# Loading three of each column block's ten transposed adjacency units from DRAM instead of turning them on the tensor engine, with the staging slots split between natural and transposed tiles

A Trainium2 kernel in raw Bass, reviewed for correctness before it was run.

## The reference

~~~python
import numpy as np
import jax
import jax.numpy as jnp
def _softmax(x, axis=-1):
    return jax.nn.softmax(x, axis=axis)
def _gelu(x):
    return jax.nn.gelu(x, approximate=True)
def _silu(x):
    return jax.nn.silu(x)
def _sigmoid(x):
    return jax.nn.sigmoid(x)
def _layernorm(x, axis=-1, eps=1e-05):
    m = jnp.mean(x, axis=axis, keepdims=True)
    v = jnp.var(x, axis=axis, keepdims=True)
    return (x - m) / jnp.sqrt(v + eps)
def _scatter_add(tgt, idx, src, axis=0):
    return tgt.at[idx].add(src)
def _segment_sum(src, seg, n):
    return jax.ops.segment_sum(src, seg, n)
kernel_name = 'mk_adj_preln_d2_adj_r2_517814'
def setup_inputs(seed: int=0):
    np.random.seed(seed)
    _w = jnp.asarray
    def _rec_inputs():
        import jax
        import jax.numpy as jnp
        _gk = jax.random.key(seed)
        x = 0.0001732 + 1 * jax.random.normal(jax.random.fold_in(_gk, 1), (5120, 64), jnp.float32)
        _a = jax.random.bernoulli(jax.random.fold_in(_gk, 2), 0.0015625, (5120, 5120))
        _af = _a.astype(jnp.float32)
        _af = _af * jax.random.uniform(jax.random.fold_in(_gk, 3), (5120, 5120), jnp.float32, 0.05, 0.02)
        adj = _af
        return (x, adj)
    x, adj = _rec_inputs()
    def _L0_gnn_setup():
        import jax, jax.numpy as jnp
        import numpy as np
        N_USERS = 2048
        N_ITEMS = 3072
        EMB = 64
        LN_EPS = 1e-05
        key = jax.random.key(seed)
        ks = jax.random.split(key, 10)
        N = N_USERS + N_ITEMS
        ego = jax.random.normal(ks[0], (N, EMB), jnp.float32)
        adj = (jax.random.uniform(ks[1], (N, N), jnp.float32) < 0.01).astype(jnp.float32) * 0.02
        xav = float(np.sqrt(6.0 / (EMB + EMB)))
        W_u = jax.random.uniform(ks[2], (EMB, EMB), jnp.float32, -xav, xav)
        W_i = jax.random.uniform(ks[3], (EMB, EMB), jnp.float32, -xav, xav)
        diag_u = jax.random.uniform(ks[4], (N_USERS,), jnp.float32, 0.99, 1.01)
        diag_i = jax.random.uniform(ks[5], (N_ITEMS,), jnp.float32, 0.99, 1.01)
        par_u = jax.random.uniform(ks[6], (2,), jnp.float32, 0.0, 0.99)
        par_i = jax.random.uniform(ks[7], (2,), jnp.float32, 0.0, 0.99)
        ln_gamma = jnp.ones((EMB,), jnp.float32)
        ln_beta = jnp.zeros((EMB,), jnp.float32)
        return {'ego_embeddings': ego, 'adj': adj, 'W_u': W_u, 'diag_u': diag_u, 'par_u': par_u, 'W_i': W_i, 'diag_i': diag_i, 'par_i': par_i, 'ln_gamma': ln_gamma, 'ln_beta': ln_beta}
    _L0_gnn_all = _L0_gnn_setup()
    _L0_gnn_in = {k: v for k, v in _L0_gnn_all.items() if k in ('W_u', 'diag_u', 'par_u', 'W_i', 'diag_i', 'par_i', 'ln_gamma', 'ln_beta')}
    del _L0_gnn_all
    def _L1_gnn_setup():
        import jax, jax.numpy as jnp
        import numpy as np
        N = 8192
        F = 64
        O = 64
        key = jax.random.key(seed)
        k1, k2, k3 = jax.random.split(key, 3)
        features = jax.random.normal(k1, (N, F), dtype=jnp.float32)
        adj = jax.random.uniform(k2, (N, N), dtype=jnp.float32)
        W = jax.random.normal(k3, (O, 2 * F), dtype=jnp.float32)
        return {'features': features, 'adj': adj, 'W': W}
    _L1_gnn_all = _L1_gnn_setup()
    _L1_gnn_in = {k: v for k, v in _L1_gnn_all.items() if k in ('W',)}
    del _L1_gnn_all
    return {'x': x, 'adj': adj, 'L0_gnn_W_u': _L0_gnn_in['W_u'], 'L0_gnn_diag_u': _L0_gnn_in['diag_u'], 'L0_gnn_par_u': _L0_gnn_in['par_u'], 'L0_gnn_W_i': _L0_gnn_in['W_i'], 'L0_gnn_diag_i': _L0_gnn_in['diag_i'], 'L0_gnn_par_i': _L0_gnn_in['par_i'], 'L0_gnn_ln_gamma': _L0_gnn_in['ln_gamma'], 'L0_gnn_ln_beta': _L0_gnn_in['ln_beta'], 'L1_gnn_W': _L1_gnn_in['W']}
def reference(x, adj, L0_gnn_W_u, L0_gnn_diag_u, L0_gnn_par_u, L0_gnn_W_i, L0_gnn_diag_i, L0_gnn_par_i, L0_gnn_ln_gamma, L0_gnn_ln_beta, L1_gnn_W):
    import jax
    import jax.numpy as jnp
    def _L0_gnn_ref(ego_embeddings, adj, W_u, diag_u, par_u, W_i, diag_i, par_i, ln_gamma, ln_beta):
        import jax, jax.numpy as jnp
        import numpy as np
        N_USERS = 2048
        N_ITEMS = 3072
        EMB = 64
        LN_EPS = 1e-05
        nu = diag_u.shape[0]
        res = ego_embeddings
        ego_u = ego_embeddings[:nu]
        ego_i = ego_embeddings[nu:]
        u = par_u[0] * par_u[1] * (diag_u[:, None] * ego_u @ W_u) + ego_u
        i = par_i[0] * par_i[1] * (diag_i[:, None] * ego_i @ W_i) + ego_i
        e = jnp.concatenate([u, i], axis=0)
        h = adj @ (adj.T @ e)
        mu = jnp.mean(h, axis=-1, keepdims=True)
        var = jnp.var(h, axis=-1, keepdims=True)
        out = (h - mu) * jax.lax.rsqrt(var + LN_EPS) * ln_gamma + ln_beta + res
        return out
    def _L1_gnn_ref(features, adj, W):
        import jax, jax.numpy as jnp
        import numpy as np
        N = 8192
        F = 64
        O = 64
        deg = jnp.sum(adj, axis=1, keepdims=True)
        neigh = adj @ features / (deg + 1.0)
        data = jnp.concatenate([features, neigh], axis=-1)
        return data @ W.T
    h = jnp.maximum(_layernorm(x, axis=-1), 0.0)
    x = x + _L0_gnn_ref(h, adj, L0_gnn_W_u, L0_gnn_diag_u, L0_gnn_par_u, L0_gnn_W_i, L0_gnn_diag_i, L0_gnn_par_i, L0_gnn_ln_gamma, L0_gnn_ln_beta)
    h = jnp.maximum(_layernorm(x, axis=-1), 0.0)
    x = x + _L1_gnn_ref(h, adj, L1_gnn_W)
    return x
_drawn_inputs = setup_inputs
def setup_inputs(seed=0):
    import zlib
    import numpy as np
    out = dict(_drawn_inputs(seed))
    spreads = {'L0_gnn_ln_gamma': (1.0, 0.2), 'L0_gnn_ln_beta': (0.0, 0.1)}
    factors = {}
    for name, (base, spread) in spreads.items():
        noise = np.random.default_rng([zlib.crc32(name.encode()), seed]).standard_normal(out[name].shape)
        drawn = base * np.exp(spread * noise) if base else spread * noise
        out[name] = jnp.asarray(drawn.astype(out[name].dtype))
    for name, factor in factors.items():
        out[name] = (out[name] * factor).astype(out[name].dtype)
    return out
~~~

## The kernel before

This version passed the check below.

~~~python
from contextlib import ExitStack
import concourse.bass as bass
from concourse import mybir
F32 = mybir.dt.float32
F32R = mybir.dt.float32r
BF16 = mybir.dt.bfloat16
ALU = mybir.AluOpType
ACT = mybir.ActivationFunctionType
AX = mybir.AxisListType
P = 128
N = 5120
D = 64
EPS = 1e-5
NT = N // P
BANK = 512
W = 256
CB = W // P
NB = N // W
Y = BANK // P
NU = NT // Y
SLOTS = 10
G = BANK // D
NG = NT // G
UT = 2048 // P
WUI = 0
WBD = WUI + 4 * D
DIAG = WBD + 4 * D
PAR = DIAG + NT
GAM = PAR + 4
BET = GAM + D
SMALL = BET + D
IN_PSUM = [0, 2, 4, 6]
IN_SBUF = [g for g in range(NU) if g not in IN_PSUM]
NS = len(IN_SBUF)
RES = NB - 1
BU = NB - 1
assert NU % SLOTS == 0 and NB % SLOTS == 0 and NU % 2 == 0 and BU % 2 == 1
def build(nc, x, units, units_T, small, out):
    with ExitStack() as ctx:
        def sb(name, shape, dt=F32):
            return ctx.enter_context(nc.sbuf_tensor(name, shape, dt))
        def sem(name):
            return ctx.enter_context(nc.semaphore(name))
        kept = sb("kept", [P, 2, CB, N], F32R)
        nat = sb("nat", [P, SLOTS, Y * W])
        ring = sb("ring", [P, 4, 2, BANK], F32R)
        eg = sb("eg", [P, NT, 2, D], F32R)
        hT = sb("hT", [P, N])
        xr = sb("xr", [P, NT, D])
        tT = sb("tT", [P, W])
        th = sb("th", [P, CB, 2, D], F32R)
        yT = sb("yT", [P, BANK])
        ident = sb("ident", [P, P])
        twoid = sb("twoid", [P, D])
        zeros = sb("zeros", [P, BANK], BF16)
        degp = sb("degp", [P, NT, NB])
        rdeg = sb("rdeg", [P, 3, NT])
        coef = sb("coef", [P, NT])
        parp = sb("parp", [P, 2])
        sm = sb("sm", [P, SMALL])
        eps = sb("eps", [P, 1])
        first = sb("first", [P, 1])
        fb = sb("fb", [P, 2, G, D])
        fT = sb("fT", [P, G // 2, P])
        st = sb("st", [P, 4, G, 6])
        mv = sb("mv", [P, 4, G, 2])
        sd = sb("sd", [P, 4, G])
        rs = sb("rs", [P, 4, G])
        nm = sb("nm", [P, 2, G])
        wui = sm[:, WUI:WBD].rearrange("p (w h d) -> p w h d", w=2, h=2)
        wbd = sm[:, WBD:DIAG].rearrange("p (h m) -> p h m", h=2)
        par = sm[:, PAR:GAM].rearrange("p (w n) -> p w n", w=2)
        gam, bet = sm[:, GAM:BET], sm[:, BET:SMALL]
        h0 = hT[:, 0:NT * D].rearrange("p (k d) -> p k d", d=D)
        hn = hT[:].rearrange("p (c q) -> p c q", c=NG)[:, :, 0:G * D]
        hn = hn.rearrange("p c (y d) -> p c y d", d=D)
        ps = ctx.enter_context(nc.psum_tensor("ps", [P, 8 * BANK], F32))
        ACC, TB, TR = 4, 5, 6
        YG, HB, FB = 2, 5, 7
        BACC, BFIN = 0, 6
        def bank(b, n=BANK):
            return ps[:, b * BANK:b * BANK + n]
        def tiles(b, n=G):
            return bank(b, n * D).rearrange("p (y d) -> p y d", d=D)
        yg = ps[:, YG * BANK:(YG + 2) * BANK].rearrange("p (y m d) -> p y m d", m=2, d=D)
        x_landed = [sem(f"x_landed{g}") for g in range(NG)]
        small_landed = sem("small_landed")
        landed = [sem(f"landed{s}") for s in range(SLOTS)]
        stored = sem("stored")
        consts = sem("consts")
        vec = sem("vec")
        pool_own = sem("pool_own")
        h0_var = sem("h0_var")
        h0_sd = sem("h0_sd")
        h0_ready = sem("h0_ready")
        h0_T = sem("h0_T")
        h0T_ready = sem("h0T_ready")
        hw_done = sem("hw_done")
        ef_ready = sem("ef_ready")
        eh_ready = sem("eh_ready")
        e_ready = sem("e_ready")
        xrb_ready = sem("xrb_ready")
        nat_h = sem("nat_h")
        nat_l = sem("nat_l")
        t_summed = sem("t_summed")
        t_copied = sem("t_copied")
        t_turned = sem("t_turned")
        t_high = sem("t_high")
        t_ready = sem("t_ready")
        h_summed = sem("h_summed")
        h_added = sem("h_added")
        h_copied = sem("h_copied")
        piece_T = sem("piece_T")
        piece_h = [sem(f"piece_h{c}") for c in range(CB)]
        piece_l = sem("piece_l")
        h_turned = sem("h_turned")
        hn_var = sem("hn_var")
        hn_sd = sem("hn_sd")
        h_centred = sem("h_centred")
        x2_ready = sem("x2_ready")
        x2_var = sem("x2_var")
        x2_sd = sem("x2_sd")
        x2_rs = sem("x2_rs")
        f_ready = sem("f_ready")
        f_T = sem("f_T")
        fT_ready = sem("fT_ready")
        y_done = sem("y_done")
        gh_ready = sem("gh_ready")
        g_ready = sem("g_ready")
        b_h = sem("b_h")
        b_l = [sem(f"b_l{c}") for c in range(CB)]
        b_used = sem("b_used")
        y_summed = sem("y_summed")
        y_copied = sem("y_copied")
        y_turned = sem("y_turned")
        y_scaled = sem("y_scaled")
        final = sem("final")
        block = ctx.enter_context(nc.Block())
        def landed_a(i, g):
            return (i * (NU // SLOTS) + g // SLOTS + 1) * 16
        def landed_b(r, u):
            per = NB // SLOTS - (u % SLOTS == SLOTS - 1)
            return (NB * NU // SLOTS + r * per + u // SLOTS + 1) * 16
        def rows_of(dram, n):
            return dram[n * P:(n + 1) * P, :] if isinstance(n, int) else dram[bass.ds(n * P, P), :]
        def parts(u, c):
            return ring[:, u % 2 * CB + c]
        def b_units(s):
            us = [u for u in range((s - 2) * 4, (s - 1) * 4) if 0 <= u < BU]
            return [us[n:n + 1] for n in range(4)]
        def h_units(s):
            return range(Y + 4 * s, min(Y + 4 * s + 4, NU))
        def row_groups(engine, steps):
            with engine.Fori(0, (NU - 2) // 2) as m:
                steps(2 * m + 1, 1)
                steps(2 * m + 2, 0)
            steps(NU - 1, 1)
        @block.sync
        def _(sp):
            def load_x(g):
                sp.dma_start(xr[:, g * G:(g + 1) * G, :], x[:, g * G:(g + 1) * G, :]).then_inc(x_landed[g], 16)
            def load_a(i, g):
                if not (isinstance(i, int) and i == 0 and g < SLOTS):
                    sp.wait_ge(piece_T, (i * NU + g - SLOTS + 1) * CB)
                sp.dma_start(nat[:, g % SLOTS], rows_of(units, i * NU + g)).then_inc(landed[g % SLOTS], 16)
            def load_b(r, u):
                if isinstance(r, int) and r == 0 and u < SLOTS:
                    sp.wait_ge(piece_T, (NB * NU + u - SLOTS + 1) * CB)
                else:
                    back = SLOTS if u >= SLOTS else BU if u == SLOTS - 1 else BU - SLOTS
                    for c in range(CB):
                        sp.wait_ge(b_l[c], r * BU + u - back + 1)
                sp.dma_start(nat[:, u % SLOTS], rows_of(units_T, r * BU + u)).then_inc(landed[u % SLOTS], 16)
            load_x(0)
            sp.dma_start(sm[:], small).then_inc(small_landed, 16)
            load_a(0, 0)
            load_x(1)
            load_a(0, 1)
            load_x(2)
            load_a(0, 2)
            load_x(3)
            load_a(0, 3)
            load_x(4)
            for g in range(4, NU):
                load_a(0, g)
            with sp.Fori(1, NB) as i:
                for g in range(NU):
                    load_a(i, g)
            for u in range(BU):
                load_b(0, u)
            with sp.Fori(1, NU) as r:
                for u in range(BU):
                    load_b(r, u)
        @block.gpsimd
        def _(pool):
            nc.gpsimd.memset(ident[:], 0.0).then_inc(pool_own, 1)
            nc.gpsimd.memset(twoid[:], 0.0).then_inc(pool_own, 1)
            nc.gpsimd.memset(zeros[:], 0.0).then_inc(consts, 1)
            nc.gpsimd.memset(eps[:], EPS).then_inc(consts, 1)
            pool.wait_ge(pool_own, 2)
            nc.gpsimd.affine_select(out=ident[:], in_=ident[:], compare_op=ALU.not_equal, fill=1.0, base=0,
                                    pattern=[[-1, P]], channel_multiplier=1).then_inc(consts, 1)
            nc.gpsimd.affine_select(out=twoid[:], in_=twoid[:], compare_op=ALU.not_equal, fill=1.0, base=0,
                                    pattern=[[-1, D]], channel_multiplier=1).then_inc(pool_own, 1)
            pool.wait_ge(pool_own, 3)
            nc.gpsimd.affine_select(out=twoid[:], in_=twoid[:], compare_op=ALU.not_equal, fill=1.0, base=-D,
                                    pattern=[[-1, D]], channel_multiplier=1).then_inc(consts, 1)
            own = 3
            def low(i, g):
                for p in range(2):
                    pool.wait_ge(nat_h, (i * NU + g) * 2 + p + 1)
                    a = (2 * g + p) % 4
                    nc.gpsimd.tensor_tensor(ring[:, a, 1, :],
                                            nat[:, g % SLOTS, p * BANK:(p + 1) * BANK],
                                            ring[:, a, 0, :].bitcast(F32),
                                            ALU.subtract).then_inc(nat_l, 1)
            low(0, 0)
            low(0, 1)
            for n in range(2, 2 * NU):
                low(n // NU, n % NU)
            with pool.Fori(2, NB) as i:
                for g in range(NU):
                    low(i, g)
            pool.wait_ge(xrb_ready, NG)
            pool.wait_ge(small_landed, 16)
            def b_low(u):
                pool.wait_ge(b_h, u * CB + 2)
                nc.gpsimd.tensor_tensor(parts(u, 1)[:, 1, :], nat[:, u % SLOTS, BANK:2 * BANK],
                                        parts(u, 1)[:, 0, :].bitcast(F32), ALU.subtract).then_inc(b_l[1], 1)
            for s in range(NG + 2):
                first, *others = b_units(s)
                for u in first:
                    b_low(u)
                if s < NG:
                    ks = slice(s * G, s * G + G)
                    pool.wait_ge(h_centred, s + 1)
                    nc.gpsimd.tensor_tensor(hn[:, s], hn[:, s], rs[:, s % 2, :].unsqueeze(2).to_broadcast([P, G, D]),
                                            ALU.mult).then_inc(pool_own, 1)
                    pool.wait_ge(pool_own, own + 1)
                    nc.gpsimd.tensor_tensor(hn[:, s], hn[:, s], gam.unsqueeze(1).to_broadcast([P, G, D]),
                                            ALU.mult).then_inc(pool_own, 1)
                    own += 2
                    pool.wait_ge(pool_own, own)
                    nc.gpsimd.tensor_tensor(xr[:, ks, :], xr[:, ks, :], hn[:, s], ALU.add).then_inc(x2_ready, 1)
                for us in others:
                    for u in us:
                        b_low(u)
        @block.tensor
        def _(pe):
            pe.wait_ge(consts, 4)
            pe.wait_ge(small_landed, 16)
            def h0_turn(g):
                pe.wait_ge(h0_ready, g + 1)
                if g >= 1:
                    pe.wait_ge(h0T_ready, g)
                for y in range(G // 2):
                    mm = nc.tensor.transpose(bank(2)[:, y * P:(y + 1) * P], h0[:, g * G + 2 * y:g * G + 2 * y + 2, :],
                                             ident[:])
                mm.then_inc(h0_T, 1)
            def h0_w(g):
                pe.wait_ge(h0T_ready, g + 1)
                if g >= 1:
                    pe.wait_ge(ef_ready, g)
                who = 0 if g * G < UT else 1
                for y in range(G):
                    mm = nc.tensor.matmul(bank(3)[:, y * D:(y + 1) * D], fT[:, y // 2, :], wui[:, who, y % 2, :],
                                          start=True, stop=True)
                mm.then_inc(hw_done, 1)
            def sum_t(i, g):
                n = i * NU + g
                if g == 0 and not (isinstance(i, int) and i == 0):
                    pe.wait_ge(t_copied, i)
                for y in range(Y):
                    if y % 2 == 0:
                        pe.wait_ge(nat_l, n * 2 + y // 2 + 1)
                    a = (2 * g + y // 2) % 4
                    for s in range(2):
                        mm = nc.tensor.matmul(bank(TB, W), eg[:, g * Y + y, :, :], ring[:, a, s, (y % 2) * W:(y % 2 + 1) * W],
                                              start=(g == 0 and y == 0 and s == 0),
                                              stop=(g == NU - 1 and y == Y - 1 and s == 1), skip_group_check=True)
                mm.then_inc(t_summed, 1)
            def turn_t(i):
                pe.wait_ge(t_copied, i + 1)
                if not (isinstance(i, int) and i == 0):
                    pe.wait_ge(h_added, i * NS)
                for c in range(CB):
                    mm = nc.tensor.matmul(bank(ACC)[:, c * D:(c + 1) * D], tT[:, c * P:(c + 1) * P], twoid[:],
                                          start=True, stop=True)
                mm.then_inc(t_turned, 1)
            def sum_h(i, g):
                n = i * NU + g
                pe.wait_ge(piece_l, (n + 1) * CB)
                if g == 0:
                    pe.wait_ge(t_ready, i + 1)
                if g in IN_PSUM:
                    to = bank(IN_PSUM.index(g))
                else:
                    to = bank(ACC)
                    if IN_SBUF.index(g) > 0:
                        pe.wait_ge(h_added, i * NS + IN_SBUF.index(g))
                for c in range(CB):
                    for s in range(2):
                        mm = nc.tensor.matmul(to, th[:, c, :, :], kept[:, s, c, g * BANK:(g + 1) * BANK],
                                              start=(g in IN_SBUF and c == 0 and s == 0),
                                              stop=(g in IN_SBUF and c == CB - 1 and s == 1), skip_group_check=True)
                mm.then_inc(h_summed, 1)
            def turn_unit(i, g):
                n = i * NU + g
                for c in range(CB):
                    if not (isinstance(i, int) and n == 0):
                        pe.wait_ge(piece_l, (n - 1) * CB + c + 1)
                    for y in range(Y):
                        mm = nc.tensor.transpose(bank(TR + c)[:, y * P:(y + 1) * P],
                                                 nat[:, g % SLOTS, y * W + c * P:y * W + (c + 1) * P], ident[:])
                    mm.then_inc(piece_T, 1)
            def block_steps(i):
                for g in range(NU):
                    sum_t(i, g)
                    if g == 0:
                        turn_unit(i, g)
                        sum_h(i - 1, g)
                    else:
                        sum_h(i - 1, g)
                        turn_unit(i, g)
                turn_t(i)
            for g in range(2):
                h0_turn(g)
                h0_w(g)
            for k in range(NG):
                pe.wait_ge(e_ready, k + 1)
                sum_t(0, 2 * k)
                if k + 2 < NG:
                    h0_turn(k + 2)
                turn_unit(0, 2 * k)
                if k + 2 < NG:
                    h0_w(k + 2)
                sum_t(0, 2 * k + 1)
                turn_unit(0, 2 * k + 1)
            turn_t(0)
            pe.wait_ge(ef_ready, NG)
            for b in range(len(IN_PSUM)):
                nc.tensor.matmul(bank(b), zeros[:, 0:P], zeros[:], start=True, stop=False, skip_group_check=True)
            with pe.Fori(1, NB) as i:
                block_steps(i)
            def turn_h(c):
                units = range((c + 1) * G // Y)
                pe.wait_ge(h_copied, len([g for g in units if g in IN_PSUM]))
                pe.wait_ge(h_added, (NB - 1) * NS + len([g for g in units if g in IN_SBUF]))
                if c >= 2:
                    pe.wait_ge(h_centred, c - 1)
                elif c == 1:
                    pe.wait_ge(piece_l, NB * NU * CB)
                for y in range(G):
                    k = c * G + y
                    mm = nc.tensor.matmul(bank(HB + c % 2)[:, y * D:(y + 1) * D], hT[:, k * P:(k + 1) * P], twoid[:],
                                          start=True, stop=True)
                mm.then_inc(h_turned, 1)
            def f_turn(c):
                pe.wait_ge(f_ready, c + 1)
                if c >= 1:
                    pe.wait_ge(fT_ready, c)
                for y in range(G // 2):
                    mm = nc.tensor.transpose(bank(FB)[:, y * P:(y + 1) * P], fb[:, c % 2, 2 * y:2 * y + 2, :], ident[:])
                mm.then_inc(f_T, 1)
            def f_w(c):
                pe.wait_ge(fT_ready, c + 1)
                if c >= 1:
                    pe.wait_ge(g_ready, c)
                else:
                    pe.wait_ge(h_copied, len(IN_PSUM))
                for y in range(G):
                    mm = nc.tensor.matmul(ps[:, YG * BANK + y * P:YG * BANK + (y + 1) * P], fT[:, y // 2, :],
                                          wbd[:, y % 2, :], start=True, stop=True)
                mm.then_inc(y_done, 1)
            def b_sum(r, u, odd=0):
                for c in range(CB):
                    pe.wait_ge(b_l[c], r * BU + u + 1)
                    for s in range(2):
                        mm = nc.tensor.matmul(bank(BACC + odd), eg[:, u * CB + c, :, :], parts(u + odd, c)[:, s, :],
                                              start=(u == 0 and c == 0 and s == 0), stop=False,
                                              skip_group_check=True)
                    mm.then_inc(b_used, 1)
            def b_kept(r, odd=0):
                for c in range(CB):
                    for s in range(2):
                        rows = slice(r * BANK, (r + 1) * BANK) if isinstance(r, int) else bass.ds(r * BANK, BANK)
                        mm = nc.tensor.matmul(bank(BACC + odd), eg[:, RES * CB + c, :, :], kept[:, s, c, rows],
                                              start=False, stop=(c == CB - 1 and s == 1), skip_group_check=True)
                mm.then_inc(y_summed, 1)
            def b_finish(r):
                pe.wait_ge(y_copied, r + 1)
                if not (isinstance(r, int) and r == 0):
                    pe.wait_ge(y_scaled, r)
                for y in range(Y):
                    mm = nc.tensor.matmul(bank(BFIN)[:, y * D:(y + 1) * D], yT[:, y * P:(y + 1) * P], twoid[:],
                                          start=True, stop=True)
                mm.then_inc(y_turned, 1)
            for g in range(Y):
                sum_h(NB - 1, g)
            turn_h(0)
            turn_h(1)
            for s in range(NG + 2):
                b = b_units(s)
                if b[0]:
                    pe.wait_ge(g_ready, s - 1)
                for u in b[0]:
                    b_sum(0, u)
                for g in h_units(s):
                    sum_h(NB - 1, g)
                if 0 <= s - 1 < NG:
                    f_turn(s - 1)
                if s + 2 < NG:
                    turn_h(s + 2)
                if 0 <= s - 1 < NG:
                    f_w(s - 1)
                for u in b[1] + b[2] + b[3]:
                    b_sum(0, u)
            b_kept(0)
            def group_steps(r, odd):
                for u in range(BU):
                    b_sum(r, u, odd)
                    if u == 3:
                        b_finish(r - 1)
                b_kept(r, odd)
            row_groups(pe, group_steps)
            b_finish(NU - 1)
        @block.scalar
        def _(act):
            act.wait_ge(consts, 4)
            def h0_std(g):
                act.wait_ge(h0_var, g + 1)
                nc.scalar.activation(sd[:, g % 2, :], mv[:, g % 2, :, 1], ACT.Sqrt, bias=eps[:]).then_inc(h0_sd, 1)
            def h0T_copy(g):
                act.wait_ge(h0_T, g + 1)
                if g >= 1:
                    act.wait_ge(hw_done, g)
                nc.scalar.copy(fT[:], bank(2).rearrange("p (y r) -> p y r", r=P)).then_inc(h0T_ready, 1)
            def e_high(g):
                act.wait_ge(ef_ready, g + 1)
                nc.scalar.copy(eg[:, g * G:(g + 1) * G, 0, :], fb[:, g % 2, :, :]).then_inc(eh_ready, 1)
            def high(i, g):
                act.wait_ge(landed[g % SLOTS], landed_a(i, g))
                if not (isinstance(i, int) and i == 0 and g < 2):
                    act.wait_ge(t_summed, i * NU + g - 1)
                for y in range(Y):
                    a = (2 * g + y // 2) % 4
                    ins = nc.scalar.activation(ring[:, a, 0, (y % 2) * W:(y % 2 + 1) * W], nat[:, g % SLOTS, y * W:(y + 1) * W],
                                               ACT.Copy, accum_out=degp[:, g * Y + y, bass.ds(i, 1)])
                    if y % 2 == 1:
                        ins.then_inc(nat_h, 1)
            def keep_high(i, g):
                if g == 0 and not (isinstance(i, int) and i == 0):
                    act.wait_ge(h_summed, (i - 1) * NU + 1)
                for c in range(0 if isinstance(i, int) and i == 0 else 1, CB):
                    act.wait_ge(piece_T, (i * NU + g) * CB + c + 1)
                    nc.scalar.copy(kept[:, 0, c, g * BANK:(g + 1) * BANK], bank(TR + c)).then_inc(piece_h[c], 1)
            def copy_t(i):
                act.wait_ge(t_summed, (i + 1) * NU)
                if not (isinstance(i, int) and i == 0):
                    act.wait_ge(t_turned, i)
                nc.scalar.copy(tT[:], bank(TB, W)).then_inc(t_copied, 1)
            def t_split(i):
                act.wait_ge(t_turned, i + 1)
                nc.scalar.copy(th[:, :, 0, :], tiles(ACC, CB)).then_inc(t_high, 1)
            def block_steps(i, more=True):
                for g in range(NU):
                    if g == NU - 1:
                        copy_t(i)
                    if g < NU - 2:
                        high(i, g + 2)
                    elif more:
                        high(i + 1, g + 2 - NU)
                    keep_high(i, g)
                t_split(i)
            nc.scalar.activation(first[:], eps[:], ACT.Sqrt)
            h0_std(0)
            h0_std(1)
            h0T_copy(0)
            high(0, 0)
            h0_std(2)
            high(0, 1)
            h0T_copy(1)
            e_high(0)
            e_high(1)
            h0_std(3)
            for k in range(NG):
                if k + 2 < NG:
                    h0T_copy(k + 2)
                for g in (2 * k, 2 * k + 1):
                    if g == NU - 1:
                        copy_t(0)
                    high(*((0, g + 2) if g < NU - 2 else (1, g + 2 - NU)))
                    keep_high(0, g)
                    if g % 2 == 0 and 1 <= k < NG - 3:
                        h0_std(k + 3)
                if k + 2 < NG:
                    e_high(k + 2)
            t_split(0)
            with act.Fori(1, NB - 1) as i:
                block_steps(i)
            block_steps(NB - 1, more=False)
            def copy_h(g):
                act.wait_ge(h_summed, (NB - 1) * NU + g + 1)
                nc.scalar.copy(hT[:, g * BANK:(g + 1) * BANK], bank(IN_PSUM.index(g))).then_inc(h_copied, 1)
            def std(c, which, have, give):
                act.wait_ge(have, c + 1)
                nc.scalar.activation(sd[:, which, :], mv[:, which, :, 1], ACT.Sqrt, bias=eps[:]).then_inc(give, 1)
            def b_high(r, u, odd=0):
                act.wait_ge(landed[u % SLOTS], landed_b(r, u))
                if isinstance(r, int) and r == 0 and u < 2:
                    act.wait_ge(t_summed, NB * NU)
                for c in range(CB):
                    if not (isinstance(r, int) and r == 0 and u < 2):
                        act.wait_ge(b_used, (r * BU + u - 2) * CB + c + 1)
                    nc.scalar.copy(parts(u + odd, c)[:, 0, :], nat[:, u % SLOTS, c * BANK:(c + 1) * BANK]
                                   ).then_inc(b_h, 1)
            def make_f(c):
                act.wait_ge(x2_rs, c + 1)
                if c >= 2:
                    act.wait_ge(f_T, c - 1)
                for y in range(G):
                    a = nc.scalar.activation(fb[:, c % 2, y, :], xr[:, c * G + y, :], ACT.Relu,
                                             bias=nm[:, c % 2, y:y + 1], scale=rs[:, 2 + c % 2, y:y + 1])
                a.then_inc(f_ready, 1)
            for g in range(Y):
                if g in IN_PSUM:
                    copy_h(g)
            std(0, 0, hn_var, hn_sd)
            for s in range(NG + 2):
                b = b_units(s)
                for u in b[0]:
                    b_high(0, u)
                if 0 <= s - 1 < NG:
                    make_f(s - 1)
                for g in h_units(s):
                    if g in IN_PSUM:
                        copy_h(g)
                for u in b[1]:
                    b_high(0, u)
                if s + 1 < NG:
                    std(s + 1, (s + 1) % 2, hn_var, hn_sd)
                if 0 <= s - 1 < NG:
                    act.wait_ge(f_T, s)
                    if s > 1:
                        act.wait_ge(y_done, s - 1)
                    nc.scalar.copy(fT[:], bank(FB).rearrange("p (y r) -> p y r", r=P)).then_inc(fT_ready, 1)
                for u in b[2]:
                    b_high(0, u)
                if s < NG:
                    std(s, 2 + s % 2, x2_var, x2_sd)
                if 0 <= s - 1 < NG:
                    act.wait_ge(y_done, s)
                    nc.scalar.copy(eg[:, (s - 1) * G:s * G, 0, :], yg[:, :, 1, :]).then_inc(gh_ready, 1)
                for u in b[3]:
                    b_high(0, u)
            def copy_y(r, odd):
                act.wait_ge(y_summed, r + 1)
                if not (isinstance(r, int) and r == 0):
                    act.wait_ge(y_turned, r)
                nc.scalar.copy(yT[:], bank(BACC + odd)).then_inc(y_copied, 1)
            def store(r):
                act.wait_ge(final, r + 1)
                ks = slice(r * Y, (r + 1) * Y) if isinstance(r, int) else bass.ds(r * Y, Y)
                act.dma_start(out[:, ks, :], xr[:, ks, :]).then_inc(stored, 16)
            def group_steps(r, odd):
                for u in range(BU):
                    b_high(r, u, odd)
                    if u == 1:
                        copy_y(r - 1, 1 - odd)
                    if u == 12:
                        store(r - 1)
            row_groups(act, group_steps)
            copy_y(NU - 1, 1)
            store(NU - 1)
            act.wait_ge(stored, 16 * NU)
        @block.vector
        def _(dve):
            own = [0]
            def link(ins):
                own[0] += 1
                ins.then_inc(vec, 1)
                dve.wait_ge(vec, own[0])
            def moments(src, which, give):
                for y in range(G):
                    ins = nc.vector.bn_stats(st[:, which, y, :], src[:, y, :])
                link(ins)
                for y in range(G):
                    ins = nc.vector.bn_aggr(mv[:, which, y, :], st[:, which, y, :])
                ins.then_inc(give, 1)
            def reciprocal(which, have, c):
                dve.wait_ge(have, c + 1)
                link(nc.vector.reciprocal(rs[:, which, :], sd[:, which, :]))
            def h0_moments(g):
                dve.wait_ge(x_landed[g], 16)
                moments(xr[:, g * G:(g + 1) * G, :], g % 2, h0_var)
            def h0_normal(g):
                ks = slice(g * G, (g + 1) * G)
                mean, inv = (a.unsqueeze(2).to_broadcast([P, G, D]) for a in (mv[:, g % 2, :, 0], rs[:, g % 2, :]))
                reciprocal(g % 2, h0_sd, g)
                link(nc.vector.tensor_tensor(h0[:, ks, :], xr[:, ks, :], mean, ALU.subtract))
                nc.vector.scalar_tensor_tensor(out=h0[:, ks, :], in0=h0[:, ks, :], scalar=0.0, in1=inv,
                                               op0=ALU.max, op1=ALU.mult).then_inc(h0_ready, 1)
            def make_e(g):
                ks = slice(g * G, (g + 1) * G)
                dve.wait_ge(hw_done, g + 1)
                dve.wait_ge(h0_ready, g + 1)
                e = fb[:, g % 2, :, :]
                link(nc.vector.tensor_tensor(e, tiles(3), coef[:, ks].unsqueeze(2).to_broadcast([P, G, D]), ALU.mult))
                nc.vector.tensor_tensor(e, e, h0[:, ks, :], ALU.add).then_inc(ef_ready, 1)
            def e_low(g):
                ks = slice(g * G, (g + 1) * G)
                dve.wait_ge(ef_ready, g + 1)
                dve.wait_ge(eh_ready, g + 1)
                nc.vector.tensor_tensor(eg[:, ks, 1, :], fb[:, g % 2, :, :], eg[:, ks, 0, :].bitcast(F32), ALU.subtract
                                        ).then_inc(e_ready, 1)
            def residual(g):
                v = xr[:, g * G:(g + 1) * G, :]
                link(nc.vector.tensor_tensor(v, v, h0[:, g * G:(g + 1) * G, :], ALU.add))
                nc.vector.tensor_tensor(v, v, bet.unsqueeze(1).to_broadcast([P, G, D]), ALU.add).then_inc(xrb_ready, 1)
            def keep_low(i, g):
                to = slice(g * BANK, (g + 1) * BANK)
                if g == 0 and not (isinstance(i, int) and i == 0):
                    dve.wait_ge(h_summed, (i - 1) * NU + 1)
                for c in range(CB):
                    if c == 0 and not (isinstance(i, int) and i == 0):
                        dve.wait_ge(piece_T, (i * NU + g) * CB + 1)
                        nc.vector.tensor_copy(kept[:, 0, 0, to], bank(TR)).then_inc(piece_h[0], 1)
                    dve.wait_ge(piece_h[c], i * NU + g + 1)
                    nc.vector.tensor_tensor(kept[:, 1, c, to], bank(TR + c), kept[:, 0, c, to].bitcast(F32),
                                            ALU.subtract).then_inc(piece_l, 1)
            def add_h(i, g):
                if g not in IN_SBUF:
                    return
                dve.wait_ge(h_summed, i * NU + g + 1)
                to = hT[:, g * BANK:(g + 1) * BANK]
                if isinstance(i, int) and i == 0:
                    nc.vector.tensor_copy(to, bank(ACC)).then_inc(h_added, 1)
                else:
                    nc.vector.tensor_tensor(to, bank(ACC), to, ALU.add).then_inc(h_added, 1)
            def t_split(i):
                dve.wait_ge(t_high, i + 1)
                nc.vector.tensor_tensor(th[:, :, 1, :], tiles(ACC, CB), th[:, :, 0, :].bitcast(F32), ALU.subtract
                                        ).then_inc(t_ready, 1)
            def block_steps(i):
                for g in range(NU):
                    add_h(i - 1, g)
                    keep_low(i, g)
                t_split(i)
            h0_moments(0)
            h0_normal(0)
            h0_moments(1)
            dve.wait_ge(small_landed, 16)
            link(nc.vector.tensor_tensor(parp[:], par[:, :, 0], par[:, :, 1], ALU.mult))
            nc.vector.tensor_scalar(coef[:, 0:UT], sm[:, DIAG:DIAG + UT], parp[:, 0:1], None, ALU.mult)
            link(nc.vector.tensor_scalar(coef[:, UT:NT], sm[:, DIAG + UT:DIAG + NT], parp[:, 1:2], None, ALU.mult))
            h0_normal(1)
            h0_moments(2)
            make_e(0)
            e_low(0)
            h0_normal(2)
            make_e(1)
            h0_moments(3)
            e_low(1)
            for k in range(NG):
                keep_low(0, 2 * k)
                if k + 3 < NG:
                    h0_normal(k + 3)
                if k + 2 < NG:
                    make_e(k + 2)
                keep_low(0, 2 * k + 1)
                if k + 2 < NG:
                    e_low(k + 2)
                if k + 4 < NG:
                    h0_moments(k + 4)
                for g in ([], [], [0], [1, 2], [3, 4])[k]:
                    residual(g)
            t_split(0)
            dve.wait_ge(xrb_ready, NG)
            block_steps(1)
            with dve.Fori(2, NB) as i:
                block_steps(i)
            def b_low(r, u, odd=0):
                for c in range(1 if isinstance(r, int) and r == 0 else CB):
                    dve.wait_ge(b_h, (r * BU + u) * CB + c + 1)
                    nc.vector.tensor_tensor(parts(u + odd, c)[:, 1, :], nat[:, u % SLOTS, c * BANK:(c + 1) * BANK],
                                            parts(u + odd, c)[:, 0, :].bitcast(F32), ALU.subtract).then_inc(b_l[c], 1)
            def x2_factors(c):
                reciprocal(2 + c % 2, x2_sd, c)
                if c >= 2:
                    dve.wait_ge(f_ready, c - 1)
                nc.vector.scalar_tensor_tensor(out=nm[:, c % 2, :], in0=mv[:, 2 + c % 2, :, 0], scalar=-1.0,
                                               in1=rs[:, 2 + c % 2, :], op0=ALU.mult, op1=ALU.mult).then_inc(x2_rs, 1)
            dve.wait_ge(nat_h, NB * NU * 2)
            link(nc.vector.tensor_reduce(rdeg[:, 0, :], degp[:], AX.X, ALU.add))
            link(nc.vector.tensor_scalar(rdeg[:, 1, :], rdeg[:, 0, :], 1.0, None, ALU.add))
            link(nc.vector.reciprocal(rdeg[:, 2, :], rdeg[:, 1, :]))
            for g in range(Y):
                add_h(NB - 1, g)
            def h_moments(c):
                dve.wait_ge(h_turned, c + 1)
                moments(tiles(HB + c % 2), c % 2, hn_var)
            h_moments(0)
            for s in range(NG + 2):
                b = b_units(s)
                if s < NG:
                    reciprocal(s % 2, hn_sd, s)
                    nc.vector.tensor_tensor(hn[:, s], tiles(HB + s % 2),
                                            mv[:, s % 2, :, 0].unsqueeze(2).to_broadcast([P, G, D]),
                                            ALU.subtract).then_inc(h_centred, 1)
                for u in b[0]:
                    b_low(0, u)
                for g in h_units(s):
                    add_h(NB - 1, g)
                if s + 1 < NG:
                    h_moments(s + 1)
                for u in b[1]:
                    b_low(0, u)
                if s < NG:
                    dve.wait_ge(x2_ready, s + 1)
                    moments(xr[:, s * G:(s + 1) * G, :], 2 + s % 2, x2_var)
                for u in b[2]:
                    b_low(0, u)
                if s < NG:
                    x2_factors(s)
                if 0 <= s - 1 < NG:
                    dve.wait_ge(gh_ready, s)
                    ks = slice((s - 1) * G, s * G)
                    nc.vector.tensor_tensor(eg[:, ks, 1, :], yg[:, :, 1, :], eg[:, ks, 0, :].bitcast(F32), ALU.subtract)
                    nc.vector.tensor_tensor(xr[:, ks, :], yg[:, :, 0, :], xr[:, ks, :], ALU.add).then_inc(g_ready, 1)
                for u in b[3]:
                    b_low(0, u)
            dve.wait_ge(b_l[1], BU)
            def finish(r):
                dve.wait_ge(y_turned, r + 1)
                ks = slice(r * Y, (r + 1) * Y) if isinstance(r, int) else bass.ds(r * Y, Y)
                if not (isinstance(r, int) and r == 0):
                    dve.wait_ge(final, r)
                v = fb[:, 0, 0:Y, :]
                nc.vector.tensor_tensor(v, tiles(BFIN, Y), rdeg[:, 2, ks].unsqueeze(2).to_broadcast([P, Y, D]),
                                        ALU.mult).then_inc(y_scaled, 1)
                dve.wait_ge(y_scaled, r + 1)
                nc.vector.tensor_tensor(xr[:, ks, :], v, xr[:, ks, :], ALU.add).then_inc(final, 1)
            def group_steps(r, odd):
                for u in range(BU):
                    b_low(r, u, odd)
                    if u == 8:
                        finish(r - 1)
            row_groups(dve, group_steps)
            finish(NU - 1)
def laid_out(x, adj, L0_gnn_W_u, L0_gnn_diag_u, L0_gnn_par_u, L0_gnn_W_i, L0_gnn_diag_i, L0_gnn_par_i,
             L0_gnn_ln_gamma, L0_gnn_ln_beta, L1_gnn_W):
    import numpy as np
    adj = np.asarray(adj)
    small = np.zeros((P, SMALL), np.asarray(x).dtype)
    for n, w in enumerate((L0_gnn_W_u, L0_gnn_W_i)):
        small[0:D, WUI + 2 * n * D:WUI + (2 * n + 1) * D] = w
        small[D:P, WUI + (2 * n + 1) * D:WUI + (2 * n + 2) * D] = w
    for m in range(2):
        wt = np.asarray(L1_gnn_W)[:, m * D:(m + 1) * D].T
        small[0:D, WBD + m * D:WBD + (m + 1) * D] = wt
        small[D:P, WBD + (2 + m) * D:WBD + (3 + m) * D] = wt
    small[:, DIAG:PAR] = np.concatenate([L0_gnn_diag_u, L0_gnn_diag_i]).reshape(NT, P).T
    small[:, PAR:PAR + 2] = L0_gnn_par_u
    small[:, PAR + 2:GAM] = L0_gnn_par_i
    small[:, GAM:BET] = L0_gnn_ln_gamma
    small[:, BET:SMALL] = L0_gnn_ln_beta
    return {
        "x": np.ascontiguousarray(np.asarray(x).reshape(NT, P, D).transpose(1, 0, 2)),
        "units": np.ascontiguousarray(adj.reshape(NU, Y, P, NB, W).transpose(3, 0, 2, 1, 4)).reshape(NB * NU * P, Y * W),
        "units_T": np.ascontiguousarray(
            adj.reshape(NU, BANK, NB, CB, P)[:, :, :BU].transpose(0, 2, 4, 3, 1)).reshape(NU * BU * P, CB * BANK),
        "small": small,
    }
def kernel(**inputs):
    import numpy as _np
    import concourse.bacc as _bacc
    from concourse import mybir as _mybir
    from concourse.bass_utils import run_bass_kernel_spmd as _run
    nc = _bacc.Bacc("TRN2", target_bir_lowering=False, num_devices=1)
    arrays, args = {}, []
    for name, a in laid_out(**inputs).items():
        arrays[f"in_{name}"] = a
        args.append(nc.dram_tensor(f"in_{name}", a.shape, _mybir.dt.from_np(a.dtype), kind="ExternalInput").ap())
    args.append(nc.dram_tensor("out", (P, NT, D), _mybir.dt.float32, kind="ExternalOutput").ap())
    build(nc, *args)
    r = _run(nc, [arrays], core_ids=[0])
    out = _np.asarray(r.results[0]["out"])
    return _np.ascontiguousarray(out.transpose(1, 0, 2)).reshape(N, D)
~~~

## The change

In the first pass every adjacency unit used to be transposed on the tensor engine and copied out of PSUM into `kept`. For units 3, 6 and 9 of each column block the transposed tile is now loaded directly from `units_T`, which saves tensor-engine time at the price of extra DMA. The ten `nat` slots become five for natural units and three for transposed ones, with two left for the second pass. `units_T` now holds all twenty column blocks, and the waits on slots, pieces and landings are recounted to match.

~~~diff
--- before.py
+++ after.py
@@ -18,8 +18,10 @@
 NB = N // W
 Y = BANK // P
 NU = NT // Y
 SLOTS = 10
+NAT_SLOTS = 5
+LOADED_T = [3, 6, 9]
 G = BANK // D
 NG = NT // G
 UT = 2048 // P
 WUI = 0
@@ -33,9 +35,10 @@
 IN_SBUF = [g for g in range(NU) if g not in IN_PSUM]
 NS = len(IN_SBUF)
 RES = NB - 1
 BU = NB - 1
-assert NU % SLOTS == 0 and NB % SLOTS == 0 and NU % 2 == 0 and BU % 2 == 1
+assert NU % NAT_SLOTS == 0 and NAT_SLOTS + len(LOADED_T) <= SLOTS and NB % SLOTS == 0 and 0 not in LOADED_T
+assert NU % 2 == 0 and BU % 2 == 1
 def build(nc, x, units, units_T, small, out):
     with ExitStack() as ctx:
         def sb(name, shape, dt=F32):
             return ctx.enter_context(nc.sbuf_tensor(name, shape, dt))
@@ -136,12 +139,28 @@
         y_scaled = sem("y_scaled")
         final = sem("final")
         block = ctx.enter_context(nc.Block())
         def landed_a(i, g):
-            return (i * (NU // SLOTS) + g // SLOTS + 1) * 16
+            return (i * (NU // NAT_SLOTS) + g // NAT_SLOTS + 1) * 16
+        def slot_T(g):
+            return NAT_SLOTS + LOADED_T.index(g)
         def landed_b(r, u):
-            per = NB // SLOTS - (u % SLOTS == SLOTS - 1)
-            return (NB * NU // SLOTS + r * per + u // SLOTS + 1) * 16
+            slot = u % SLOTS
+            in_a = NB * NU // NAT_SLOTS if slot < NAT_SLOTS else NB if slot < NAT_SLOTS + len(LOADED_T) else 0
+            per = NB // SLOTS - (slot == SLOTS - 1)
+            return (in_a + r * per + u // SLOTS + 1) * 16
+        def turned(i, g, c):
+            before = len([u for u in range(g) if u not in LOADED_T])
+            return (i * (NU - len(LOADED_T)) + before) * CB + c + 1
+        def piece(g, c):
+            return nat[:, slot_T(g), c * BANK:(c + 1) * BANK] if g in LOADED_T else bank(TR + c)
+        def wait_piece(engine, i, g, c):
+            if g in LOADED_T:
+                engine.wait_ge(landed[slot_T(g)], (i + 1) * 16)
+            else:
+                engine.wait_ge(piece_T, turned(i, g, c))
+            if (g == 0 or g in LOADED_T) and not (isinstance(i, int) and i == 0):
+                engine.wait_ge(h_summed, (i - 1) * NU + g + 1)
         def rows_of(dram, n):
             return dram[n * P:(n + 1) * P, :] if isinstance(n, int) else dram[bass.ds(n * P, P), :]
         def parts(u, c):
             return ring[:, u % 2 * CB + c]
@@ -158,20 +177,33 @@
         @block.sync
         def _(sp):
             def load_x(g):
                 sp.dma_start(xr[:, g * G:(g + 1) * G, :], x[:, g * G:(g + 1) * G, :]).then_inc(x_landed[g], 16)
+            def wait_slot(i, g):
+                if g in LOADED_T:
+                    sp.wait_ge(nat_l, (i * NU + g + 1) * 2)
+                else:
+                    sp.wait_ge(piece_T, turned(i, g, CB - 1))
             def load_a(i, g):
-                if not (isinstance(i, int) and i == 0 and g < SLOTS):
-                    sp.wait_ge(piece_T, (i * NU + g - SLOTS + 1) * CB)
-                sp.dma_start(nat[:, g % SLOTS], rows_of(units, i * NU + g)).then_inc(landed[g % SLOTS], 16)
+                if not (isinstance(i, int) and i == 0 and g < NAT_SLOTS):
+                    wait_slot(*((i, g - NAT_SLOTS) if g >= NAT_SLOTS else (i - 1, g + NU - NAT_SLOTS)))
+                slot = g % NAT_SLOTS
+                sp.dma_start(nat[:, slot], rows_of(units, i * NU + g)).then_inc(landed[slot], 16)
+                if g in LOADED_T:
+                    if not (isinstance(i, int) and i == 0):
+                        sp.wait_ge(piece_l, ((i - 1) * NU + g + 1) * CB)
+                    sp.dma_start(nat[:, slot_T(g)], rows_of(units_T, g * NB + i)).then_inc(landed[slot_T(g)], 16)
             def load_b(r, u):
                 if isinstance(r, int) and r == 0 and u < SLOTS:
-                    sp.wait_ge(piece_T, (NB * NU + u - SLOTS + 1) * CB)
+                    if u < NAT_SLOTS:
+                        wait_slot(NB - 1, u + NU - NAT_SLOTS)
+                    elif u < NAT_SLOTS + len(LOADED_T):
+                        sp.wait_ge(piece_l, ((NB - 1) * NU + LOADED_T[u - NAT_SLOTS] + 1) * CB)
                 else:
                     back = SLOTS if u >= SLOTS else BU if u == SLOTS - 1 else BU - SLOTS
                     for c in range(CB):
                         sp.wait_ge(b_l[c], r * BU + u - back + 1)
-                sp.dma_start(nat[:, u % SLOTS], rows_of(units_T, r * BU + u)).then_inc(landed[u % SLOTS], 16)
+                sp.dma_start(nat[:, u % SLOTS], rows_of(units_T, r * NB + u)).then_inc(landed[u % SLOTS], 16)
             load_x(0)
             sp.dma_start(sm[:], small).then_inc(small_landed, 16)
             load_a(0, 0)
             load_x(1)
@@ -210,9 +242,9 @@
                 for p in range(2):
                     pool.wait_ge(nat_h, (i * NU + g) * 2 + p + 1)
                     a = (2 * g + p) % 4
                     nc.gpsimd.tensor_tensor(ring[:, a, 1, :],
-                                            nat[:, g % SLOTS, p * BANK:(p + 1) * BANK],
+                                            nat[:, g % NAT_SLOTS, p * BANK:(p + 1) * BANK],
                                             ring[:, a, 0, :].bitcast(F32),
                                             ALU.subtract).then_inc(nat_l, 1)
             low(0, 0)
             low(0, 1)
@@ -304,15 +336,17 @@
                                               start=(g in IN_SBUF and c == 0 and s == 0),
                                               stop=(g in IN_SBUF and c == CB - 1 and s == 1), skip_group_check=True)
                 mm.then_inc(h_summed, 1)
             def turn_unit(i, g):
-                n = i * NU + g
+                if g in LOADED_T:
+                    return
+                last = i * NU + g - (2 if (g - 1) % NU in LOADED_T else 1)
                 for c in range(CB):
-                    if not (isinstance(i, int) and n == 0):
-                        pe.wait_ge(piece_l, (n - 1) * CB + c + 1)
+                    if not (isinstance(i, int) and i == 0 and g == 0):
+                        pe.wait_ge(piece_l, last * CB + c + 1)
                     for y in range(Y):
                         mm = nc.tensor.transpose(bank(TR + c)[:, y * P:(y + 1) * P],
-                                                 nat[:, g % SLOTS, y * W + c * P:y * W + (c + 1) * P], ident[:])
+                                                 nat[:, g % NAT_SLOTS, y * W + c * P:y * W + (c + 1) * P], ident[:])
                     mm.then_inc(piece_T, 1)
             def block_steps(i):
                 for g in range(NU):
                     sum_t(i, g)
@@ -438,23 +472,21 @@
             def e_high(g):
                 act.wait_ge(ef_ready, g + 1)
                 nc.scalar.copy(eg[:, g * G:(g + 1) * G, 0, :], fb[:, g % 2, :, :]).then_inc(eh_ready, 1)
             def high(i, g):
-                act.wait_ge(landed[g % SLOTS], landed_a(i, g))
+                act.wait_ge(landed[g % NAT_SLOTS], landed_a(i, g))
                 if not (isinstance(i, int) and i == 0 and g < 2):
                     act.wait_ge(t_summed, i * NU + g - 1)
                 for y in range(Y):
                     a = (2 * g + y // 2) % 4
-                    ins = nc.scalar.activation(ring[:, a, 0, (y % 2) * W:(y % 2 + 1) * W], nat[:, g % SLOTS, y * W:(y + 1) * W],
+                    ins = nc.scalar.activation(ring[:, a, 0, (y % 2) * W:(y % 2 + 1) * W], nat[:, g % NAT_SLOTS, y * W:(y + 1) * W],
                                                ACT.Copy, accum_out=degp[:, g * Y + y, bass.ds(i, 1)])
                     if y % 2 == 1:
                         ins.then_inc(nat_h, 1)
             def keep_high(i, g):
-                if g == 0 and not (isinstance(i, int) and i == 0):
-                    act.wait_ge(h_summed, (i - 1) * NU + 1)
                 for c in range(0 if isinstance(i, int) and i == 0 else 1, CB):
-                    act.wait_ge(piece_T, (i * NU + g) * CB + c + 1)
-                    nc.scalar.copy(kept[:, 0, c, g * BANK:(g + 1) * BANK], bank(TR + c)).then_inc(piece_h[c], 1)
+                    wait_piece(act, i, g, c)
+                    nc.scalar.copy(kept[:, 0, c, g * BANK:(g + 1) * BANK], piece(g, c)).then_inc(piece_h[c], 1)
             def copy_t(i):
                 act.wait_ge(t_summed, (i + 1) * NU)
                 if not (isinstance(i, int) and i == 0):
                     act.wait_ge(t_turned, i)
@@ -618,16 +650,14 @@
                 link(nc.vector.tensor_tensor(v, v, h0[:, g * G:(g + 1) * G, :], ALU.add))
                 nc.vector.tensor_tensor(v, v, bet.unsqueeze(1).to_broadcast([P, G, D]), ALU.add).then_inc(xrb_ready, 1)
             def keep_low(i, g):
                 to = slice(g * BANK, (g + 1) * BANK)
-                if g == 0 and not (isinstance(i, int) and i == 0):
-                    dve.wait_ge(h_summed, (i - 1) * NU + 1)
                 for c in range(CB):
                     if c == 0 and not (isinstance(i, int) and i == 0):
-                        dve.wait_ge(piece_T, (i * NU + g) * CB + 1)
-                        nc.vector.tensor_copy(kept[:, 0, 0, to], bank(TR)).then_inc(piece_h[0], 1)
+                        wait_piece(dve, i, g, c)
+                        nc.vector.tensor_copy(kept[:, 0, 0, to], piece(g, 0)).then_inc(piece_h[0], 1)
                     dve.wait_ge(piece_h[c], i * NU + g + 1)
-                    nc.vector.tensor_tensor(kept[:, 1, c, to], bank(TR + c), kept[:, 0, c, to].bitcast(F32),
+                    nc.vector.tensor_tensor(kept[:, 1, c, to], piece(g, c), kept[:, 0, c, to].bitcast(F32),
                                             ALU.subtract).then_inc(piece_l, 1)
             def add_h(i, g):
                 if g not in IN_SBUF:
                     return
@@ -767,9 +797,9 @@
     return {
         "x": np.ascontiguousarray(np.asarray(x).reshape(NT, P, D).transpose(1, 0, 2)),
         "units": np.ascontiguousarray(adj.reshape(NU, Y, P, NB, W).transpose(3, 0, 2, 1, 4)).reshape(NB * NU * P, Y * W),
         "units_T": np.ascontiguousarray(
-            adj.reshape(NU, BANK, NB, CB, P)[:, :, :BU].transpose(0, 2, 4, 3, 1)).reshape(NU * BU * P, CB * BANK),
+            adj.reshape(NU, BANK, NB, CB, P).transpose(0, 2, 4, 3, 1)).reshape(NU * NB * P, CB * BANK),
         "small": small,
     }
 def kernel(**inputs):
     import numpy as _np
~~~

## The check

The check is the build for the chip, then a run in the instruction-level simulator with its race detector on. The run must end, and the outputs must be finite and agree with the reference within bounds. The ways it can end:

A. it passes
B. a data race: two accesses to the same memory (SBUF, PSUM or DRAM) that nothing orders, a PSUM bank conflict among them
C. a semaphore race: a wait that different increments can meet, or an increment or clear that is not ordered with a wait and can change what the wait sees
D. deadlock or hang: instructions wait on each other for ever, whether the build finds the cycle, the simulator stops, or the run times out
E. NaN or inf turns up in an output or on the way
F. wrong values: finite, but they differ from the reference by more than the check allows
G. a read of memory that was never written or still holds another tile's data, or an access out of bounds
H. the build refuses the kernel: no space, an operand or instruction that the hardware rules do not allow, or a check of the builder such as low-precision accumulation
I. the chip stops the program with an error

## The review, before the run

Constants: NU=10, NB=20, CB=2, NAT_SLOTS=5, LOADED_T=[3,6,9]. Each column block therefore turns seven units and loads three.

**Overwriting `kept`.** This place deserves the least trust. PE reads `kept` for (i-1, g) in `sum_h(i - 1, g)`. For a turned unit with g≥1, `turn_unit(i, g)` follows that `sum_h` in PE order, so `piece_T` covers the hazard. Loaded units have no turn. `wait_piece` adds `engine.wait_ge(h_summed, (i - 1) * NU + g + 1)` for them and for g=0.
- Both writers of `kept[:, 0]` pass through it: ACT for c=1, and DVE for c=0 when i≥1.
- The `kept[:, 1]` writes come later in DVE order.
- Block 0 has no earlier reader.

**Natural slots.** The readers are ACT `high`, Pool `low` and, for turned units, PE.
- Turned units are released by `turned(i, g, CB - 1)`. PE reaches that only after `sum_t` waited on `nat_l`, so all three readers are finished.
- Loaded units are released by `nat_l >= (i*NU+g+1)*2`. Pool waited on `nat_h`, and PE does not read the slot.
- The previous user of a slot is five units back, and `(i - 1, g + NU - NAT_SLOTS)` names it correctly.

**Transposed slots.** A reload waits for `piece_l >= ((i-1)*NU+g+1)*CB`. DVE's c=1 subtract has by then waited on `piece_h[1]`, which covers ACT's read. In block 0 ACT reads both halves, and both `piece_h` waits cover it. DVE's reads are ordered after landing by its own wait or through ACT.

**Landing counts.**
- A natural slot takes two loads per block, 40 in all. A transposed slot takes 20. Slots 8 and 9 take none.
- `landed_b` starts from 40, 20 and 0 accordingly.
- Each reload waits for consumption, so two DMAs never share one semaphore in flight.
- At the hand-over, u=0..4 wait on units 5..9 of block 19, and u=5..7 wait on `piece_l` of units 3, 6 and 9. u=8 and 9 use fresh slots.

**`piece_T` and banks 6/7.**
- There are 14 increments per block, and `turned` uses `(i*7 + before)*2 + c + 1`.
- `turn_unit` waits on the last unit really turned. For g=4 that is unit 2, for g=7 unit 5, and for g=0 unit 8 of the block before.
- No two loaded units are adjacent, so subtracting 2 is right.
- `piece_l` of that unit implies both ACT and DVE have left the bank.
- Later users of banks 6 and 7 follow `turn_h(1)`, which still waits for `NB * NU * CB`.

**Deadlock.**
- ACT runs `high` two units ahead. Loading unit n+2 needs unit n-3 released, which happened earlier.
- The transposed reload needs a piece from ten units back, also earlier.
- At (i, 9), `h_summed` needs `sum_t(i, 9)`, fed by `high(i, 9)` two steps before. It also needs `add_h(i-1, 8)`, which DVE issues before `keep_low(i, 8)`.
- - `high(i+1, 1)` needs `nat_l` of (i, 6).
- In block 0 all x loads are issued before the first waiting load, g=5.
- No cycle was found.

**Layout.** `units_T` block g*NB+i holds adj[g*512+b, i*256+c*128+p] at [p, c*512+b]. That is the orientation the PE turn leaves in `bank(TR + c)`. The second pass now indexes `r * NB + u`, and the largest index into `units_T`, 199 (`g*NB+i` at g=9, i=19), is in bounds. RES=19 is still taken from `kept`.

**Build and numerics.**
- - For loaded units both operands of the DVE subtract now lie in SBUF, and both start at partition 0.
- - SBUF allocation is unchanged, and every `piece` slice is [128, 512].
- The same engines round the same values to `F32R`.
- Integer-plus-register expressions were already used in the old `landed_b`.

**Semaphore producers.** `nat_l`, `piece_l`, `h_summed` and `piece_T` each have one. `piece_h[0]` passes from ACT to DVE only after DVE has waited for all ten block-0 increments.

Chances: A 89%, B 4%, C 1%, D 3%, E 0.5%, F 1%, G 0.5%, H 1%, I 0%.

Forecast: A

## The result

The version passed the check.

## Which parts matter

Each of these was run through the same check:

- the change without its part at lines 447 to 456 (from `ins = nc.scalar.activation(ring[:, a, 0, (y % 2) * W:(y % 2 + 1) * W],`) of the kernel before: failed with a data race ("RaceCondition: Single-core race (core 0) / READ(nat) without proper synchronization with prior op WRITE(nat) that updates landed6 to 16, but this READ only waited on landed6 >= 0. The prior op is SDMA packets on HWDGE queue of SP (qSPDynamicHW) engines 0,1,2,3,4,5,6,7,8,9,10,11,12,13,14,15 (#14 on engine 0). / Prior Instruction I-68 :  SP DMACopy out=[dt.float32@nat_set+6144:[[10240, 128], [1, 1024]]] in=[dt.float32@in_units_T_set+15728640:[[1024, 128], [1, 1024]]] queue=qSPDynamicHW mode=Copy oob_is_err=True cce_op=AluOpType.bypass single_packet=False a")
- the change without its part at lines 622 to 771 (from `if g == 0 and not (isinstance(i, int) and i == 0):`) of the kernel before: was refused by the build ("IndexError: For AP AP { tensor: Py(0x7f33828956c0), offset: Int(0), ap: BoxedI64Pairs([[1024, 24320], [1, 1024]]), const_val: None, runtime_checks: RuntimeChecks(None), dep_tracking_offset: None }, index DynSlice(start=RuntimeValue(val=BinaryOp(left=RuntimeValue(val=BinaryOp(left=RuntimeValue(val=RegisterHandles(handles=(RegisterHandle(name="SP_SP___fori_76_i_snap_79", engine=SP),)), min_val=1, max_val=19, guaranteed_mod_val=0, out_of_modulus=1), right=RuntimeValue(val=180, min_val=180, max_val=180, guaranteed_mod_val=0, out_of_modulus=180), op=add), min")

## Why

**Two slot numberings on one tensor.** `nat` now serves both natural tiles, at `g % NAT_SLOTS`, and transposed tiles, at `slot_T(g)`. ACT, Pool, PE and the load must all use the new index.

The first reduced run bears on ACT's share of this. It reverts ACT's read to `g % SLOTS` (together with `keep_high`) and keeps the wait on `landed[g % NAT_SLOTS]`. The simulator then reports a race on `nat`: the write "updates landed6 to 16", and the read "only waited on landed6 >= 0".
- The source offset 15728640 divided by 1024 is row 15360, which is 128-row block 120 = 6*NB + 0. That is the transposed tile of unit 6 in block 0, in slot 6.
- The printed message ends before it names the reader. By code order it is most likely `high(0, 6)`, which reads slot 6 while waiting for slot 1.
- In the same run `high(0, 5)` reads slot 5 and is not what is reported. `load_a` issues the transposed tile of unit 3 before unit 5, but that of unit 6 after natural unit 6. The DMA page of the Trainium skill says a completion increment lands only after earlier writes of that DMA engine. This may explain the difference; no run shows it.

**The layout of `units_T`.** Block 19 is now needed, and the index is `g * NB + i`. The second reduced run brings back the old array. Its 24320 rows are 190 blocks, and the build refuses an index of 180 plus a register from 1 to 19. That is g=9, which can reach block 199. The new `NU * NB * P` holds 200 blocks. The same run also reverted `keep_low`, but the build stopped before that could be judged.

**Overwriting `kept`.** `sum_h(i - 1, g)` reads the columns that block i refills. For turned units with g≥1, `piece_T` comes later in PE order. Loaded units have no turn, so `wait_piece` adds `engine.wait_ge(h_summed, (i - 1) * NU + g + 1)`.
- DVE's own `add_h` already waits for units 3 and 9, which are in `IN_SBUF`. For unit 6, which is in `IN_PSUM`, only the new wait orders DVE.
- ACT's c=1 copy needs it for all three. Its earlier `t_summed` wait covers `sum_t(i, g)`, and PE issues that before `sum_h(i - 1, g)`.

A version without this wait alone was not run.

**The recount of `piece_T`.** There are now 14 increments per block. With the old `(i * NU + g) * CB + c + 1`, unit 4 in block 0 would wait for 9, but `turn_unit(0, 4)` only reaches 7 and 8. PE's next turn, `turn_unit(0, 5)`, gives 9. It comes later in PE order and first waits for `piece_l` ≥ 9. DVE's `keep_low(0, 4)` supplies that, and it waits for the very ACT copy that is stuck. The result would be a deadlock; no run shows it, since the first reduced run, which carries the old count in `keep_high`, is reported as a race.

**Slot reuse and hand-over.**
- Loaded units release their natural slot by `nat_l`, turned units by `turned(i, g, CB - 1)`. Transposed slots are released by the block before's `piece_l`.
- The first pass makes 40 loads per natural slot, 20 per transposed slot and none in slots 8 and 9. `landed_b` starts from these numbers.

**What the evidence leaves open.** The full run shows that all of this together passes the check. The two reduced runs bear only on ACT's slot index and on the array, and each reverts other lines as well. No run shows which of the other waits is necessary, or whether the change saves time.

## On a chip

Nothing shown ran on a chip, so the speed of the exchange of tensor-engine turns for extra DMA is open. For loaded units the DVE subtract now takes both inputs from SBUF, which by the SBUF page of the Trainium skill contends with Pool instructions that read SBUF, as `low` does; that concerns time. Both inputs start at partition 0 in the code, so the different-quadrant hang described by the Vector engine page is not met.

## The review in hindsight

The forecast was right. The step that decided it was naming, for each refill of `kept`, which order protects it: `turn_unit` after `sum_h` for turned units with g≥1, and the `h_summed` wait for g=0 and for loaded units. The landing counts of 40, 20 and 0 and the largest index of 199 were worked out with numbers, and the second reduced run confirms that the index range matters.

One gap is real. By code order, the first reduced run most likely fails because ACT reads `nat` under the old slot number. The review reasons about who releases each slot but never states that it checked every read and write site for the new index: `high`, `low`, `turn_unit` and `load_a`. They all carry `g % NAT_SLOTS`, so the conclusion stands.

The review also treats the `h_summed` wait as covering both engines alike. It does not say that DVE already waits in `add_h` for units 3 and 9. Among the loaded units, the new wait is therefore essential for DVE only at unit 6, and for ACT at all three.

## What to carry to other kernels

When one staging tensor is split into two slot numberings, check that for each tile every read, write and semaphore uses the same numbering; in the first reduced run ACT's read was left on the old one, which is most likely the race reported. When a change indexes more of a DRAM array, recompute the array's extent beside the largest index, including the loop register's upper bound; the second reduced run was refused for exactly this. When a producing instruction is removed, list what its semaphore also ordered, such as a refill behind an earlier read, and give each such order that no other wait already covers a wait of its own.
